# A change to a kernel

A Trainium2 kernel in Tile for eight cores. Each change is traced through the code before it is run; then its result is given, and at the end why.

## The inputs

From the reference program:

~~~python
kernel_name = 'mk_conv_seq_d2_conv_nchw384_93e2cc'
def setup_float32(seed: int = 0):
    np.random.seed(seed)
    _w = jnp.asarray
    def _rec_inputs():
        import jax
        import jax.numpy as jnp
        _gk = jax.random.key(0)
        x = 7.572e-06 + 1 * jax.random.normal(jax.random.fold_in(_gk, 1), (32, 384, 28, 28), jnp.float32)
        return x
    x = _rec_inputs()
    def _L0_conv_setup():
        import jax, jax.numpy as jnp
        import numpy as np
        C = 384
        H = 4 * C
        EPS_LN = 1e-06
        EPS_GRN = 1e-06
        key = jax.random.key(0)
        ks = jax.random.split(key, 8)
        x = jax.random.normal(ks[0], (32, C, 28, 28), dtype=jnp.float32)
        dw_w = jax.random.normal(ks[1], (C, 1, 7, 7), dtype=jnp.float32) * 0.02
        dw_b = jnp.zeros((C,), dtype=jnp.float32)
        ln_g = jnp.ones((C,), dtype=jnp.float32)
        ln_b = jnp.zeros((C,), dtype=jnp.float32)
        w1 = jax.random.normal(ks[2], (C, H), dtype=jnp.float32) * 0.02
        b1 = jnp.zeros((H,), dtype=jnp.float32)
        grn_g = jnp.zeros((H,), dtype=jnp.float32)
        grn_b = jnp.zeros((H,), dtype=jnp.float32)
        w2 = jax.random.normal(ks[3], (H, C), dtype=jnp.float32) * 0.02
        b2 = jnp.zeros((C,), dtype=jnp.float32)
        return {'x': x, 'dw_w': dw_w, 'dw_b': dw_b, 'ln_g': ln_g, 'ln_b': ln_b, 'w1': w1, 'b1': b1, 'grn_g': grn_g, 'grn_b': grn_b, 'w2': w2, 'b2': b2}
    _L0_conv_all = _L0_conv_setup()
    _L0_conv_in = {k: v for k, v in _L0_conv_all.items() if k in ('dw_w', 'dw_b', 'ln_g', 'ln_b', 'w1', 'b1', 'grn_g', 'grn_b', 'w2', 'b2', )}
    del _L0_conv_all
    def _L1_conv_setup():
        import jax, jax.numpy as jnp
        import numpy as np
        B, C, H, W_SP = (32, 384, 64, 64)
        R = 8
        STD = 0.02
        key = jax.random.key(0)
        ks = jax.random.split(key, 6)
        return {'x': jax.random.normal(ks[0], (B, C, H, W_SP), dtype=jnp.float32), 'W1': jax.random.normal(ks[1], (R, C), dtype=jnp.float32) * STD, 'W2_1': jax.random.normal(ks[2], (R, C // R), dtype=jnp.float32) * STD, 'W2_2': jax.random.normal(ks[3], (R,), dtype=jnp.float32) * STD, 'W3': jax.random.normal(ks[4], (R, C), dtype=jnp.float32) * STD, 'Wfc': jax.random.normal(ks[5], (C, 3 * R), dtype=jnp.float32) * STD}
    _L1_conv_all = _L1_conv_setup()
    _L1_conv_in = {k: v for k, v in _L1_conv_all.items() if k in ('W1', 'W2_1', 'W2_2', 'W3', 'Wfc', )}
    del _L1_conv_all
    return {
        "x": x,
        "L0_conv_dw_w": _L0_conv_in["dw_w"],
        "L0_conv_dw_b": _L0_conv_in["dw_b"],
        "L0_conv_ln_g": _L0_conv_in["ln_g"],
        "L0_conv_ln_b": _L0_conv_in["ln_b"],
        "L0_conv_w1": _L0_conv_in["w1"],
        "L0_conv_b1": _L0_conv_in["b1"],
        "L0_conv_grn_g": _L0_conv_in["grn_g"],
        "L0_conv_grn_b": _L0_conv_in["grn_b"],
        "L0_conv_w2": _L0_conv_in["w2"],
        "L0_conv_b2": _L0_conv_in["b2"],
        "L1_conv_W1": _L1_conv_in["W1"],
        "L1_conv_W2_1": _L1_conv_in["W2_1"],
        "L1_conv_W2_2": _L1_conv_in["W2_2"],
        "L1_conv_W3": _L1_conv_in["W3"],
        "L1_conv_Wfc": _L1_conv_in["Wfc"],
    }
def setup_inputs():
    return {k: jnp.asarray(v).astype(jnp.bfloat16) for k, v in setup_float32(0).items()}
~~~

## The kernel

This version passes the check below.

~~~python
from concourse import mybir, bass, masks
from concourse.libnrt import PhysicalAddress, get_dma_mask_from_physical, logical_to_physical_core_id
BF = mybir.dt.bfloat16
F32 = mybir.dt.float32
U32 = mybir.dt.uint32
ET = mybir.EngineType
ACT = mybir.ActivationFunctionType
ALU = mybir.AluOpType
AX = mybir.AxisListType
G8 = [list(range(8))]
def input_shard_spec():
    a = ("core_a", "core_b", "hbm")
    return {"L0_conv_dw_w": (a, None, None, None), "L0_conv_dw_b": (a,)}
def kernel(tc, ins, outs):
    nc = tc.nc
    x, out = ins["x"], outs[0]
    xf = x[:, :, :, :].rearrange("n c h w -> n c (h w)")
    of = out[:, :, :, :].rearrange("n c h w -> n c (h w)")
    pid_s = nc.sync.partition_id()
    T0 = logical_to_physical_core_id(0, 0)
    MASK = [0] + [get_dma_mask_from_physical(logical_to_physical_core_id(r, 0), T0) for r in range(1, 8)]
    with (
        tc.sbuf_pool(name="per", bufs=1) as per,
        tc.tile_pool(name="dr", bufs=1, space=bass.MemoryType.DRAM) as dr,
        tc.sbuf_pool(name="lnp", bufs=2) as lnp,
        tc.sbuf_pool(name="lny", bufs=1) as lny,
        tc.psum_pool(name="pmm", bufs=2) as pmm,
        tc.psum_pool(name="pm2", bufs=1) as pm2,
        tc.psum_pool(name="psm", bufs=2) as psm,
        tc.manual_schedule(engines={ET.PE, ET.DVE, ET.Activation, ET.Pool, ET.SP}),
    ):
        vs = dr.tile([48, 640], BF, name="vs")
        yrt = per.tile([128, 10976], BF, name="yrt")
        yr = [yrt[:, 2688 * k:2688 * k + 2688].rearrange("p (r b c) -> p r b c", r=8, b=7) for k in range(4)]
        xrt = per.tile([128, 4, 3, 784], BF, name="xrt")
        xres = [xrt[:, k, :, :] for k in range(4)]
        ident = per.tile([128, 128], BF, name="ident")
        sel = per.tile([128, 112], BF, name="sel")
        neghalf = per.tile([128, 7], F32, name="neghalf")
        warm = per.tile([128, 1], F32, name="warm")
        half = per.tile([128, 12], F32, name="half")
        ones = per.tile([128, 128], F32, name="ones")
        w1 = per.tile([128, 3, 1536], BF, name="w1")
        w2 = per.tile([128, 12, 384], BF, name="w2")
        b2t = per.tile([128, 5], F32, name="b2t")
        prm = per.tile([128, 45], F32, name="prm")
        gbb = per.tile([128, 12], BF, name="gbb")
        b1, gg = prm[:, 0:12], prm[:, 12:24]
        big = [0]
        def bank2():
            big[0] = (big[0] + 1) % 3
            if big[0]:
                return pmm.tile([128, 2, 512], F32, name="pm", tag="mm")
            return pm2.tile([128, 2, 512], F32, name="pn", tag="m2")
        lng, lnb, b2 = prm[:, 36:39], prm[:, 39:42], prm[:, 42:45]
        aT = per.tile([128, 3, 3, 8], BF, name="aT")
        fc = per.tile([128, 3, 24], BF, name="fc")
        fcT = per.tile([8, 3, 384], BF, name="fcT")
        scl = per.tile([8, 3], F32, name="scl")
        w22 = per.tile([8, 1], BF, name="w22")
        pv = per.tile([48, 128], BF, name="pv")
        aW = per.tile([8, 3, 384], BF, name="aW")
        w21 = per.tile([8, 48], BF, name="w21")
        def ln_stats(k):
            st = lnp.tile([128, 7, 6], F32, name="st")
            mv = lnp.tile([128, 7, 2], F32, name="mv")
            rs = lnp.tile([128, 7], F32, name="rs")
            for b in range(7):
                nc.vector.bn_stats(out=st[:, b, :], in_=yr[k][:, :, b, :])
                yield
            for b in range(7):
                nc.vector.bn_aggr(out=mv[:, b, :], in_=st[:, b, :])
            nc.vector.tensor_scalar_add(rs[:], mv[:, :, 1], 1e-6)
            nc.gpsimd.tensor_tensor(out=rs[:, 0:4], in0=rs[:, 0:4], in1=neghalf[:, 0:4], op=ALU.pow)
            nc.gpsimd.tensor_tensor(out=rs[:, 4:7], in0=rs[:, 4:7], in1=neghalf[:, 4:7], op=ALU.pow)
            yield mv, rs
        def ln_norm(k, mv, rs):
            yn = lny.tile([128, 7, 8, 48], BF, name="yn")
            for b in range(7):
                nc.vector.tensor_scalar(out=yn[:, b, :, :], in0=yr[k][:, :, b, :], scalar1=mv[:, b, 0:1], scalar2=rs[:, b:b + 1],
                                        op0=ALU.subtract, op1=ALU.mult)
            return yn
        def ln_t(yn, ynT, i, dve, pt=None):
            ynf = yn[:].rearrange("p b r c -> p b (r c)")
            (b0, nb_), j = ((0, 4), (4, 3))[i // 3], i % 3
            if pt is None:
                pt = psm.tile([128, 448], F32, name="pt2", tag="s")
            for b in range(nb_):
                nc.tensor.matmul(pt[:, 112 * b:112 * b + 112], ynf[:, b0 + b, 128 * j:128 * j + 128], sel[:], start=True, stop=True)
            o, i_ = ynT[:, j, 112 * b0:112 * (b0 + nb_)], pt[:, 0:112 * nb_]
            if dve:
                nc.vector.tensor_scalar(out=o, in0=i_, scalar1=lng[:, j:j + 1], scalar2=lnb[:, j:j + 1], op0=ALU.mult, op1=ALU.add)
            else:
                nc.scalar.activation(out=o, in_=i_, func=ACT.Identity, bias=lnb[:, j:j + 1], scale=lng[:, j:j + 1])
        early = tc.sbuf_pool(name="early", bufs=1)
        with early as ea, tc.collective(replica_groups=G8, shared_outs=yr, sems=3, stream="x") as cx:
            dw = ea.tile([48, 7, 7], BF, name="dw")
            dwb = ea.tile([48, 1], BF, name="dwb")
            vt = ea.tile([48, 640], BF, name="vt")
            xr = [ea.tile([96, 4, 784], BF, name=f"xr{k}") for k in range(4)]
            TG = (16, 16, 16)
            T = [ea.tile([113, n, 384], BF, name=f"T{i}") for i, n in enumerate(TG)]
            TC = [(T[i], c) for i, n in enumerate(TG) for c in range(n)]
            xTf = [ea.tile([113, 336 * n], BF, name=f"xT{i}") for i, n in enumerate((8, 8, 8, 8))]
            xT = [v[:].rearrange("p (c n b) -> p c n b", c=48, b=7) for v in xTf]
            ys = [ea.tile([128, n, 7, 48], BF, name=f"y{i}") for i, n in enumerate((8, 8, 8, 8))]
            junk = ea.tile([128, 512], BF, name="junk")
            one = ea.tile([128, 1], BF, name="one")
            v0 = vs[:]
            def load_x(k, n2, eng, pid):
                eng.dma_start(out=xr[k][48 * n2:48 * n2 + 48, :, :],
                              in_=xf[8 * k + n2:8 * k + 8:2, bass.ds(pid * 48, 48), :].rearrange("m c f -> c m f"))
            def load_T(i, hi, eng):
                c0 = sum(TG[:i])
                src = bass.AP(v0.tensor, v0.offset + c0 * 640 + 128, [[1, 28], [640, TG[i]], [1, 256]])
                eng.dma_start(out=T[i][28 * hi:28 * hi + 28, :, 128 - 32 * hi:384 - 32 * hi], in_=src)
            def load_Tb(i, eng):
                c0 = sum(TG[:i])
                eng.dma_start(out=T[i][112:113, :, 128:256], in_=vs[c0:c0 + TG[i], 512:640].unsqueeze(0))
            def clear_T(i, eng):
                for e0, e1 in ((0, 128), (288, 384)):
                    eng.memset(T[i][0:112, :, :].bitcast(F32)[:, :, e0 // 2:e1 // 2], 0.0)
            nc.sync.dma_start(out=dw[:], in_=ins["L0_conv_dw_w"][:, 0, :, :])
            nc.scalar.dma_start(out=dwb[:], in_=ins["L0_conv_dw_b"][:].unsqueeze(1))
            nc.vector.memset(warm[:], 0.0)
            nc.vector.memset(one[:], 1.0)
            nc.vector.memset(junk[:].bitcast(F32), 0.0)
            nc.vector.memset(vt[:, 0:512].bitcast(F32), 0.0)
            clear_T(0, nc.vector)
            nc.vector.tensor_copy(vt[:, 156:156 + 224].rearrange("p (i j) -> p i j", j=32)[:, :, 0:7], dw[:])
            nc.vector.tensor_copy(vt[:, 512:640], dwb[:].to_broadcast([48, 128]))
            clear_T(1, nc.vector)
            nc.vector.memset(xTf[0][96:113, :].bitcast(U32), 0x3F803F80)
            masks.make_identity(nc, ident[:])
            clear_T(2, nc.gpsimd)
            nc.scalar.activation(out=warm[:], in_=warm[:], func=ACT.Gelu)
            def spin(n):
                p = bank2()
                for _ in range(n):
                    nc.tensor.matmul(p[:, 0, :], junk[:, 0:128], junk[:], start=True, stop=True)
            load_x(0, 0, nc.sync, pid_s)
            nc.scalar.copy(xTf[1][96:113, :], one[96:113, :].to_broadcast([17, 2688]))
            nc.sync.dma_start(out=vs[:], in_=vt[:])
            load_x(0, 1, nc.sync, pid_s)
            load_x(1, 0, nc.sync, pid_s)
            load_x(1, 1, nc.sync, pid_s)
            for i in range(3):
                for hi in range(4):
                    load_T(i, hi, nc.sync)
            for k in range(2, 4):
                load_x(k, 0, nc.sync, pid_s)
                load_x(k, 1, nc.sync, pid_s)
            r0 = 0
            for nm, n in (("b1", 12), ("grn_g", 12), ("grn_b", 12), ("ln_g", 3), ("ln_b", 3), ("b2", 3)):
                nc.gpsimd.dma_start(out=pv[r0:r0 + n, :], in_=ins["L0_conv_" + nm][:].rearrange("(j p) -> j p", p=128))
                r0 += n
            for i in range(3):
                load_Tb(i, nc.gpsimd)
            nc.gpsimd.memset(sel[:], 1.0)
            nc.gpsimd.affine_select(out=sel[:].rearrange("p (a b) -> p a b", a=4), in_=sel[:].rearrange("p (a b) -> p a b", a=4),
                                    pattern=[[32, 4], [1, 28]], compare_op=ALU.is_equal, fill=0.0, base=-127, channel_multiplier=1)
            nc.gpsimd.memset(neghalf[:], -0.5)
            nc.gpsimd.memset(half[:], 0.5)
            nc.gpsimd.memset(b2t[:], 0.0)
            nc.gpsimd.memset(ones[:], 1.0)
            nc.gpsimd.memset(scl[:], 1.0)
            nc.gpsimd.dma_start(out=fc[:], in_=ins["L1_conv_Wfc"][:, :].rearrange("(j p) r -> p j r", p=128))
            nc.gpsimd.dma_start(out=aW[:, 0, :], in_=ins["L1_conv_W1"][:, :])
            nc.gpsimd.dma_start(out=aW[:, 2, :], in_=ins["L1_conv_W3"][:, :])
            nc.gpsimd.dma_start(out=w21[:], in_=ins["L1_conv_W2_1"][:, :])
            nc.gpsimd.dma_start(out=w22[:], in_=ins["L1_conv_W2_2"][:].unsqueeze(1))
            def xpose(k, m):
                if m % 2:
                    pt = psm.tile([128, 512], F32, name="px", tag="s")[0:112, :]
                else:
                    pt = bank2()[0:112, 0, :]
                pt = pt.bitcast(BF)[:, 0:672].rearrange("p (b c) -> p b c", b=7)
                for b in range(7):
                    nc.tensor.transpose(pt[:, b, :], xr[k][:, m, 112 * b:112 * b + 112], ident[0:96, 0:96])
                o = xT[k][0:112, :, 2 * m:2 * m + 2, :]
                o, i_ = o.rearrange("p c n b -> p n c b"), pt.rearrange("p b (n c) -> p n c b", n=2)
                if m % 2 == 0 and k < 3:
                    nc.vector.tensor_copy(o, i_)
                else:
                    nc.scalar.copy(o, i_)
            def conv(o, c, i):
                Tc, cc = TC[c]
                xc = xT[i][:, c, :, :]
                nc.tensor.matmul(o, Tc[:, cc, 128:256], xc, start=True, stop=False)
                nc.tensor.matmul(o[:, :, 0:6], Tc[0:112, cc, 256:384], xc[0:112, :, 1:7], start=False, stop=False)
                nc.tensor.matmul(o[:, :, 1:7], Tc[0:112, cc, 0:128], xc[0:112, :, 0:6], start=False, stop=True)
            def convp(i, c0):
                split = i < 2 and c0 == 32
                pc = None if split else bank2()
                for g in range(2):
                    pg = psm.tile([128, 512], F32, name="pc", tag="s")[:, 0:448] if split else pc[:, g, 0:448]
                    c1 = c0 + 8 * g
                    for ci in range(8):
                        conv(pg[:, 56 * ci:56 * ci + 56].rearrange("p (n b) -> p n b", b=7), c1 + ci, i)
                    o, i_ = ys[i][:, :, :, c1:c1 + 8].rearrange("p n b c -> p c (n b)"), pg.rearrange("p (c m) -> p c m", c=8)
                    if i == 1:
                        nc.vector.tensor_copy(o, i_)
                    else:
                        nc.scalar.copy(o, i_)
            def exch(k, src, sem):
                return cx.remote_dma_broadcast_einops(yr[k].rearrange("p r b c -> p r (b c)"), src.rearrange("p s b c -> p s (b c)"),
                                                      remote_sem=sem, rearrange="R p S e -> S p R e")
            def prep(i):
                if i == 0:
                    pp = psm.tile([128, 45], BF, name="pp", tag="s")
                    nc.tensor.transpose(pp[:], pv[0:45, :], ident[0:45, 0:45])
                    nc.vector.tensor_copy(prm[:], pp[:])
                    nc.vector.tensor_copy(gbb[:], pp[:, 24:36])
                elif i == 4:
                    pa = psm.tile([128, 3, 3, 8], BF, name="pa", tag="s")
                    for s in range(3):
                        for j in range(3):
                            nc.tensor.transpose(pa[:, s, j, :], aW[:, s, 128 * j:128 * j + 128], ident[0:8, 0:8])
                    nc.vector.tensor_copy(aT[:], pa[:])
                else:
                    s = i - 1
                    pf = psm.tile([8, 3, 128], BF, name="pf", tag="s")
                    for j in range(3):
                        nc.tensor.transpose(pf[:, j, :], fc[:, j, 8 * s:8 * s + 8], ident[:])
                    nc.vector.tensor_copy(fcT[:, s, :].rearrange("p (j c) -> p j c", j=3), pf[:])
            spin(11)
            for k in range(2):
                for m in range(4):
                    xpose(k, m)
            spin(3)
            am = aW[:, 1, :].rearrange("p (r g) -> p r g", g=48)
            nc.gpsimd.tensor_copy(am, w21[:].unsqueeze(1).to_broadcast([8, 8, 48]))
            nc.gpsimd.affine_select(out=am, in_=am, pattern=[[-1, 8], [0, 48]], compare_op=ALU.is_equal, fill=0.0, base=0, channel_multiplier=1)
            nc.gpsimd.tensor_copy(scl[:, 1:2], w22[:])
            for i in range(2, 4):
                nc.gpsimd.memset(xTf[i][96:113, :].bitcast(U32), 0x3F803F80)
            for c0 in range(0, 32, 16):
                convp(0, c0)
                convp(1, c0)
            prep(0)
            convp(0, 32)
            n0 = exch(0, ys[0][:], cx.sems[0])
            convp(1, 32)
            n1 = exch(1, ys[1][:], cx.sems[1])
            pid_g = nc.gpsimd.partition_id()
            nc.gpsimd.dma_start(out=w1[:], in_=ins["L0_conv_w1"][:, :].rearrange("(j p) f -> p j f", p=128))
            nc.gpsimd.dma_start(out=w2[:], in_=ins["L0_conv_w2"][:, :].rearrange("(j p) f -> p j f", p=128))
            for k in range(4):
                nc.gpsimd.dma_start(out=xres[k], in_=xf[bass.ds(pid_g + 8 * k, 1), :, :].rearrange("n (j c) f -> c (n j) f", j=3))
            for k, m in ((2, 0), (2, 1), (2, 2), (2, 3), (3, 0), (3, 1)):
                xpose(k, m)
            convp(2, 0)
            xpose(3, 2)
            xpose(3, 3)
            cx.wait_inc(cx.sems[0], n0, acquire=[yr[0]])
            r = list(ln_stats(0))[-1]
            cx.wait_inc(cx.sems[1], n1, acquire=[yr[1]])
            st1 = ln_stats(1)
            for _ in range(3):
                next(st1)
            yn = ln_norm(0, *r)
            yT = lnp.tile([128, 3, 784], BF, name="ynT")
            convp(2, 16)
            convp(2, 32)
            n2 = exch(2, ys[2][:], cx.sems[2])
            convp(3, 0)
            convp(3, 16)
            ln_t(yn, yT, 0, True)
            ln_t(yn, yT, 1, True)
            convp(3, 32)
            for i in range(2, 6):
                ln_t(yn, yT, i, i % 2 == 0, bank2()[:, 0, :] if i > 3 else None)
            n2 += exch(3, ys[3][:], cx.sems[2])
            cx.wait_inc(cx.sems[2], n2, acquire=[yr[2], yr[3]])
        with (
            tc.sbuf_pool(name="late", bufs=2, reuse_waits="tile") as la,
            tc.sbuf_pool(name="gp", bufs=9, reuse_waits="tile") as gp,
            tc.sbuf_pool(name="zp", bufs=5, reuse_waits="tile") as zp,
            tc.sbuf_pool(name="land", bufs=1, reuse_waits="tile") as lp,
        ):
            lda = [lp.tile([128, 7, 784], BF, name=f"ld{j}")[:] for j in range(3)]
            ldb = [yrt[:, 0:5488], yrt[:, 5488:10976], xrt[:, 0:3, :, :].rearrange("p k j f -> p (k j f)")[:, 0:5488]]
            ldb = [v.rearrange("p (n f) -> p n f", n=7) for v in ldb]
            ja = lp.tile([128, 784], BF, name="ja")
            jd = lp.tile([128, 784], BF, name="jd")
            LAG = (3, 3, 5, 5)
            SQA = ((1, 3, 5, 8), (2, 3, 4, 6, 7, 8), (2, 3, 4, 6, 7, 8), (2, 3, 4, 6, 10))
            G = [[None] * 4 for _ in range(4)]
            ss = [None] * 4
            w2s = [None] * 4
            z = [[None] * 3 for _ in range(4)]
            stt = [None] * 4
            pm = [None]
            pend = []
            mid = {}
            PX = ((0, 400), (400, 656), (656, 784))
            zsteps = set()
            def mlp1(k, f, ynT):
                if f == 0:
                    ss[k] = la.tile([128, 12], F32, name="ss")
                if f % 3 == 0:
                    G[k][f // 3] = gp.tile([128, 3, 784], BF, name="G")
                g = G[k][f // 3][:, f % 3, :]
                p = bank2() if k == 0 else pmm.tile([128, 2, 512], F32, name="pm", tag="mm")
                for h, j in [(h, j) for h in range(2) for j in range(3)] if (k, f) == (0, 0) else [(h, j) for j in range(3) for h in range(2)]:
                    nc.tensor.matmul(p[:, h, 0:392], w1[:, j, 128 * f:128 * f + 128], ynT[:, j, 392 * h:392 * h + 392],
                                     start=(j == 0), stop=(j == 2))
                nc.scalar.activation(out=g.rearrange("p (h q) -> p h q", h=2), in_=p[:, :, 0:392], func=ACT.Gelu, bias=b1[:, f:f + 1], scale=1.0)
                if f in SQA[k]:
                    nc.scalar.activation(out=ja[:], in_=g, func=ACT.Square, accum_out=ss[k][:, f:f + 1])
                else:
                    pend.append(lambda: nc.vector.tensor_tensor_reduce(out=jd[:], in0=g, in1=g, scale=1.0, scalar=0.0, op0=ALU.mult, op1=ALU.add,
                                                                       accum_out=ss[k][:, f:f + 1]))
            def grn_pow(k, gx, f0, f1):
                if 0 not in gx:
                    gx[0] = la.tile([128, 12], F32, name="gx")
                nc.gpsimd.tensor_tensor(out=gx[0][:, f0:f1], in0=ss[k][:, f0:f1], in1=half[:, f0:f1], op=ALU.pow)
            def grn(k, gx):
                pg = psm.tile([128, 12], F32, name="pg", tag="s")
                nc.tensor.matmul(pg[:], ones[:], gx[:], start=True, stop=True)
                mg = la.tile([128, 1], F32, name="mg")
                nc.vector.tensor_reduce(out=mg[:], in_=pg[:], axis=AX.X, op=ALU.add)
                nc.vector.tensor_scalar(out=mg[:], in0=mg[:], scalar1=1.0 / 1536, scalar2=1e-6, op0=ALU.mult, op1=ALU.add)
                nc.vector.reciprocal(mg[:], mg[:])
                sc = la.tile([128, 12], F32, name="sc")
                nc.vector.scalar_tensor_tensor(out=sc[:], in0=gx[:], scalar=mg[:], in1=gg, op0=ALU.mult, op1=ALU.mult)
                nc.vector.tensor_scalar_add(sc[:], sc[:], 1.0)
                w2s[k] = la.tile([128, 12, 384], BF, name="w2s")
                def scale(f0, f1):
                    for f in range(f0, f1):
                        nc.vector.tensor_scalar(out=w2s[k][:, f, :], in0=w2[:, f, :], scalar1=sc[:, f:f + 1], scalar2=None, op0=ALU.mult)
                scale(0, 9 if k == 3 else 12)
                if k == 3:
                    at(12 * 4 + 6, lambda: scale(9, 12))
            def p2(k, j):
                if (k, j) in ((2, 2), (3, 1), (3, 2)):
                    return pmm.tile([128, 2, 512], F32, name="pm", tag="mm")
                return pm2.tile([128, 2, 512], F32, name="pn", tag="m2")
            def mlp2(k, c):
                j, q = c // 4, c % 4
                if c == 0:
                    stt[k] = la.tile([128, 3, 5], F32, name="stt")
                if q == 0:
                    pm[0] = p2(k, j)
                p = pm[0]
                if (k, j) == (3, 2):
                    if q > 1:
                        pm[0] = p2(3, 3 - q) if q == 3 else p2(3, 1)
                    a, b = PX[max(q - 1, 0)]
                    for f in (range(6 * q, 6 * q + 6) if q < 2 else range(12)):
                        nc.tensor.matmul(pm[0][:, 0, 0:b - a], w2s[k][:, f, 128 * j:128 * j + 128], G[k][f // 3][:, f % 3, a:b],
                                         start=(f == 0), stop=(f == 11))
                    return
                for i, (f, h) in enumerate([(f, h) for f in range(3 * q, 3 * q + 3) for h in range(2)]):
                    if (k, c, i) in mid:
                        mid[k, c, i]()
                    nc.tensor.matmul(p[:, h, 0:392], w2s[k][:, f, 128 * j:128 * j + 128], G[k][f // 3][:, f % 3, 392 * h:392 * h + 392],
                                     start=(f == 0), stop=(f == 11))
            def stat_dve(k, j):
                z[k][j] = zp.tile([128, 784], F32, name="z")
                zj = z[k][j][:]
                if (k, j) != (3, 2):
                    nc.vector.tensor_tensor_reduce(out=zj.rearrange("p (h q) -> p h q", h=2), in0=pm[0][:, :, 0:392],
                                                   in1=xres[k][:, j, :].rearrange("p (h q) -> p h q", h=2), scale=1.0,
                                                   scalar=-3.0e38, op0=ALU.add, op1=ALU.max, accum_out=stt[k][:, 1, j:j + 1])
                    nc.vector.tensor_reduce(out=stt[k][:, 2, j:j + 1], in_=zj, axis=AX.X, op=ALU.min)
            def stat_act(k, j):
                nc.scalar.activation(out=ja[:], in_=z[k][j][:], func=ACT.Copy, scale=1.0 / 784, accum_out=stt[k][:, 0, j:j + 1])
            def stat_px(h):
                a, b = PX[h]
                zh, t = z[3][2][:, a:b], stt[3]
                src, dst = 2 + h, (3, 4, 2)[h]
                nc.vector.tensor_tensor_reduce(out=zh, in0=pm[0][:, 0, 0:b - a], in1=xres[3][:, 2, a:b], scale=1.0,
                                               scalar=t[:, 1, src:src + 1] if h else -3.0e38, op0=ALU.add, op1=ALU.max,
                                               accum_out=t[:, 1, dst:dst + 1])
                nc.scalar.activation(out=ja[:, a:b], in_=zh, func=ACT.Copy, scale=1.0 / 784, accum_out=t[:, 0, dst:dst + 1])
                nc.vector.tensor_scalar(out=jd[:, a:b], in0=zh, scalar1=0.0, scalar2=t[:, 2, src:src + 1] if h else 3.0e38, op0=ALU.add, op1=ALU.min,
                                        accum_out=t[:, 2, dst:dst + 1])
            def gate_a(k):
                sb = la.tile([128, 3, 5], BF, name="sb")
                n = 5 if k == 3 else 3
                nc.vector.tensor_tensor(out=sb[:, :, 0:n], in0=stt[k][:, :, 0:n], in1=b2t[:, 0:n].unsqueeze(1).to_broadcast([128, 3, n]), op=ALU.add)
                pc = psm.tile([128, 8], F32, name="pcm", tag="s")
                for s in range(3):
                    m = n if s == 0 else 3
                    for j in range(m):
                        nc.tensor.matmul(pc[0:8, s:s + 1], aT[:, s, min(j, 2), :], sb[:, s, j:j + 1], start=(j == 0), stop=(j == m - 1))
                cb = la.tile([8, 3], BF, name="cb")
                nc.vector.tensor_tensor(out=cb[:], in0=pc[0:8, 0:3], in1=scl[:], op=ALU.mult)
                return cb
            def gate_b(k, cb):
                pl = psm.tile([128, 8], F32, name="pl", tag="s")
                for j in range(3):
                    for s in range(3):
                        nc.tensor.matmul(pl[:, j:j + 1], fcT[:, s, 128 * j:128 * j + 128], cb[:, s:s + 1], start=(s == 0), stop=(s == 2))
                lg = la.tile([128, 3], F32, name="lg")
                nc.vector.tensor_tensor(out=lg[:], in0=pl[:, 0:3], in1=b2t[:, 0:3], op=ALU.add)
                if k < 2:
                    nc.vector.tensor_scalar(out=lg[:], in0=lg[:], scalar1=0.5, scalar2=None, op0=ALU.mult)
                return lg, [la.tile([128, 784], BF, name=f"o{j}") for j in range(3)]
            def sigm(k, j, lg, o):
                zj = z[k][j][:]
                if k < 2:
                    nc.scalar.activation(out=zj, in_=zj, func=ACT.Tanh, bias=lg[:, j:j + 1], scale=0.5)
                    return
                for a, b in ((0, 392), (392, 784)) if (k, j) == (3, 0) else ((0, 784),):
                    nc.scalar.activation(out=o[j][:, a:b], in_=zj[:, a:b], func=ACT.Sigmoid, bias=lg[:, j:j + 1], scale=1.0)
            def affine(k, j, o):
                nc.vector.tensor_scalar(out=o[j][:], in0=z[k][j][:], scalar1=0.5, scalar2=0.5, op0=ALU.mult, op1=ALU.add)
            def gather(k, o):
                ld = ldb if k == 2 else lda
                ns = (3, 3, 4, 5)[k]
                if k == 3:
                    parts = [(0, 0, 392, 0), (0, 392, 784, 0), (1, 0, 784, 1), (2, 0, 392, 2), (2, 392, 784, 3)]
                else:
                    parts = [(j, 0, 784, j) for j in range(3)]
                with tc.collective(replica_groups=G8, shared_outs=ld, sems=ns, stream=f"g{k % 2}", alternate_barrier_sems=True) as cg:
                    for arm in tc.SwitchCoreId([ET.Pool, ET.SP], n=128):
                        rank = arm.logical % 8
                        base = arm.logical - rank
                        t0 = PhysicalAddress.from_phys(logical_to_physical_core_id(base, 0), node_id=0)
                        mask = get_dma_mask_from_physical(arm.pa.phys, t0.phys)
                        if rank:
                            for j, a, b, sm in parts:
                                cg.remote_dma(ld[j][:, rank - 1, a:b], o[j][:, a:b], remote_sem=cg.sems[ns - 1 if k > 1 and rank == 1 else sm],
                                              pid=t0.pnc, routing_id=t0.rid, dma_engine_mask=mask)
                        else:
                            cg.wait_entry_barrier(synchronizes=ld)
                            for j in range(3):
                                nc.sync.dma_start(out=of[8 * k, 128 * j:128 * j + 128, :], in_=o[j][:])
                            def store(j, r0, r1, a, b):
                                nc.sync.dma_start(out=of[8 * k + r0:8 * k + r1, 128 * j:128 * j + 128, a:b].rearrange("n c f -> c n f"),
                                                  in_=ld[j][:, r0 - 1:r1 - 1, a:b])
                            n = [get_dma_mask_from_physical(logical_to_physical_core_id(base + r, 0), t0.phys).bit_count() for r in range(8)]
                            r0 = 1
                            if k > 1:
                                r0 = 2
                                cg.wait_inc(cg.sems[ns - 1], len(parts) * n[1], acquire=[ld[j][:, 0:1, :] for j in range(3)])
                                for j in range(3):
                                    store(j, 1, 2, 0, 784)
                            for i, (j, a, b, sm) in enumerate(parts):
                                if i + 1 < len(parts) and parts[i + 1][3] == sm:
                                    continue
                                m = sum(p[3] == sm for p in parts)
                                a = 0 if m > 1 else a
                                cg.wait_inc(cg.sems[sm], m * sum(n[r0:8]), acquire=[ld[j][:, r0 - 1:7, a:b]])
                                store(j, r0, 8, a, b)
            hooks = {}
            def at(t, fn):
                hooks.setdefault(t, []).append(fn)
            LN = {}
            def sched_ln(k, t0, n, t1, t2):
                def start():
                    LN[k] = [st1 if k == 1 else ln_stats(k), None, None, None]
                def stat_step():
                    LN[k][1] = next(LN[k][0])
                def norm():
                    LN[k][2] = ln_norm(k, *LN[k][1])
                    LN[k][3] = lnp.tile([128, 3, 784], BF, name="ynT")
                at(t0, start)
                for i in range(5 if k == 1 else 8):
                    at(t0 + i // n, stat_step)
                at(t1, norm)
                for i in range(6):
                    zsteps.add(t2 + i // 2)
                    at(t2 + i // 2, lambda i=i: ln_t(LN[k][2], LN[k][3], i, i % 2 == 0))
            LN[0] = [None, None, None, yT]
            for i, t in ((1, 0), (2, 4), (3, 11), (4, 13)):
                at(t, lambda i=i: prep(i))
            sched_ln(1, 0, 8, 3, 7)
            for k in range(4):
                e = 12 * (k + 1)
                gx = {}
                for f0, f1, t0 in ((0, 6, 7), (6, 9, 10), (9, 11, 11), (11, 12, 11)):
                    at(e - 12 + t0, lambda k=k, gx=gx, f0=f0, f1=f1: grn_pow(k, gx, f0, f1))
                at(e + 1, lambda k=k, gx=gx: grn(k, gx[0]))
                d0 = e + LAG[k]
                for j in range(3):
                    if (k, j) != (3, 2):
                        at(d0 + 4 * j + 3, lambda k=k, j=j: stat_dve(k, j))
                        zsteps.add(d0 + 4 * j + 3)
                        at(d0 + 4 * j + 4, lambda k=k, j=j: stat_act(k, j))
                    else:
                        at(d0 + 4 * j + 1, lambda: (stat_dve(3, 2), stat_px(0)))
                        at(d0 + 4 * j + 2, lambda: stat_px(1))
                        at(d0 + 4 * j + 3, lambda: stat_px(2))
                if k < 2:
                    sched_ln(k + 2, e + 3, 2, e + 7, e + 8)
                g0 = d0 + (13, 13, 13, 12)[k]
                ob = {}
                def ga(k=k, ob=ob):
                    ob[0] = gate_a(k)
                def gb(k=k, ob=ob):
                    ob[1] = gate_b(k, ob[0])
                if k == 2:
                    mid[3, 1, 5] = ga
                    mid[3, 2, 2] = gb
                else:
                    at(g0, ga)
                    at(g0 + (k < 3), gb)
                for j in range(3):
                    at(d0 + (14, 14, 14, 12)[k] + j * (k < 2), lambda k=k, j=j, ob=ob: sigm(k, j, *ob[1]))
                    if k < 2:
                        at(d0 + 15 + j, lambda k=k, j=j, ob=ob: affine(k, j, ob[1][1]))
                at(d0 + (17, 17, 14, 12)[k], lambda k=k, ob=ob: gather(k, ob[1][1]))
            at(12 * 4 + 2, lambda: nc.scalar.activation(out=warm[:], in_=warm[:], func=ACT.Sigmoid))
            for t in range(12 * 5 + LAG[3] + 1):
                if t < 48:
                    mlp1(t // 12, t % 12, LN[t // 12][3][:])
                if t not in zsteps:
                    while pend:
                        pend.pop(0)()
                for k in range(4):
                    if 0 <= t - 12 * (k + 1) - LAG[k] < 12:
                        mlp2(k, t - 12 * (k + 1) - LAG[k])
                if t == 12:
                    pb2 = psm.tile([128, 16], F32, name="pb2", tag="s")
                    for j in range(3):
                        for f in range(12):
                            nc.tensor.matmul(pb2[:, j:j + 1], w2[:, f, 128 * j:128 * j + 128], gbb[:, f:f + 1], start=(f == 0), stop=(f == 11))
                    nc.vector.tensor_tensor(out=b2t[:, 0:3], in0=pb2[:, 0:3], in1=b2, op=ALU.add)
                for fn in hooks.get(t, ()):
                    fn()
                while pend:
                    pend.pop(0)()
~~~

## The check

Each version is built for the chip and then run in the instruction-level simulator with its race detector on. The run must end, and the outputs must be finite and agree with the reference within bounds. A version can fail by a data race, a semaphore race, a deadlock, NaN or inf, wrong values, a read of memory that it has not written, or a refusal by the build. The simulator fills memory that was never written with NaN and refuses most reads of bytes that still belong to an earlier tile. Tile gives a tile its slot at its first write; tiles of one tag take their slots in the order in which the code first writes them, while other ready work may be reordered; a deadlock over slots is found when the kernel is built.

## Change 1, to the kernel above

~~~diff
--- before.py
+++ after.py
@@ -17,6 +17,7 @@
     xf = x[:, :, :, :].rearrange("n c h w -> n c (h w)")
     of = out[:, :, :, :].rearrange("n c h w -> n c (h w)")
     pid_s = nc.sync.partition_id()
+    pid_a = nc.scalar.partition_id()
     T0 = logical_to_physical_core_id(0, 0)
     MASK = [0] + [get_dma_mask_from_physical(logical_to_physical_core_id(r, 0), T0) for r in range(1, 8)]
     with (
@@ -139,9 +140,9 @@
                 for _ in range(n):
                     nc.tensor.matmul(p[:, 0, :], junk[:, 0:128], junk[:], start=True, stop=True)
             load_x(0, 0, nc.sync, pid_s)
+            load_x(0, 1, nc.scalar, pid_a)
             nc.scalar.copy(xTf[1][96:113, :], one[96:113, :].to_broadcast([17, 2688]))
             nc.sync.dma_start(out=vs[:], in_=vt[:])
-            load_x(0, 1, nc.sync, pid_s)
             load_x(1, 0, nc.sync, pid_s)
             load_x(1, 1, nc.sync, pid_s)
             for i in range(3):
@@ -190,15 +191,13 @@
                 nc.tensor.matmul(o[:, :, 0:6], Tc[0:112, cc, 256:384], xc[0:112, :, 1:7], start=False, stop=False)
                 nc.tensor.matmul(o[:, :, 1:7], Tc[0:112, cc, 0:128], xc[0:112, :, 0:6], start=False, stop=True)
             def convp(i, c0):
-                split = i < 2 and c0 == 32
-                pc = None if split else bank2()
+                pc = bank2()
+                for ci in range(16):
+                    conv(pc[:, ci // 8, 56 * (ci % 8):56 * (ci % 8) + 56].rearrange("p (n b) -> p n b", b=7), c0 + ci, i)
                 for g in range(2):
-                    pg = psm.tile([128, 512], F32, name="pc", tag="s")[:, 0:448] if split else pc[:, g, 0:448]
                     c1 = c0 + 8 * g
-                    for ci in range(8):
-                        conv(pg[:, 56 * ci:56 * ci + 56].rearrange("p (n b) -> p n b", b=7), c1 + ci, i)
-                    o, i_ = ys[i][:, :, :, c1:c1 + 8].rearrange("p n b c -> p c (n b)"), pg.rearrange("p (c m) -> p c m", c=8)
-                    if i == 1:
+                    o, i_ = ys[i][:, :, :, c1:c1 + 8].rearrange("p n b c -> p c (n b)"), pc[:, g, 0:448].rearrange("p (c m) -> p c m", c=8)
+                    if g == 0 and i < 2:
                         nc.vector.tensor_copy(o, i_)
                     else:
                         nc.scalar.copy(o, i_)
@@ -283,7 +282,7 @@
             ldb = [v.rearrange("p (n f) -> p n f", n=7) for v in ldb]
             ja = lp.tile([128, 784], BF, name="ja")
             jd = lp.tile([128, 784], BF, name="jd")
-            LAG = (3, 3, 5, 5)
+            LAG = (4, 4, 5, 5)
             SQA = ((1, 3, 5, 8), (2, 3, 4, 6, 7, 8), (2, 3, 4, 6, 7, 8), (2, 3, 4, 6, 10))
             G = [[None] * 4 for _ in range(4)]
             ss = [None] * 4
@@ -507,7 +506,7 @@
             for t in range(12 * 5 + LAG[3] + 1):
                 if t < 48:
                     mlp1(t // 12, t % 12, LN[t // 12][3][:])
-                if t not in zsteps:
+                if t not in zsteps or t % 12 == 11:
                     while pend:
                         pend.pop(0)()
                 for k in range(4):
~~~

### Trace

1. Hunks in order.
 (a) `pid_a = nc.scalar.partition_id()`: a new register value on Activation.
 (b) `load_x(0, 1, ...)` moves from the SP queue to the Activation queue and is issued earlier. It touches `xr[0][48:96]`.
 (c) `convp`: the `split` path through `psm` tag "s" goes. All 16 channels go into one `bank2()` tile (two banks), then come two copies, g=0 on DVE for i<2 and the rest on ACT. It touches tags mm, m2, s and `ys[i]`.
 (d) `LAG` for k=0,1 goes from 3 to 4. It shifts mlp2, stats, gates, sigm, affine and gather, plus slots of `G`, `w2s`, `z`, `stt`, `o*`, `lda`.
 (e) The pre-mlp2 drain of `pend` also runs when `t % 12 == 11`.

2. Hunk (a)+(b). Is the register used on its own engine? `load_x(0, 1, nc.scalar, pid_a)` issues through `eng.dma_start` with `bass.ds(pid * 48, 48)`, and pid comes from `nc.scalar`, so yes. The DMA is a bf16 to bf16 plain copy, legal on an Activation (HWDGE) queue. Destination partitions are 48..95, and the SP copy covers 0..47, so the two are disjoint. The reader is `nc.tensor.transpose(..., xr[k][:, m, ...])` over all 96 partitions. It needs both completions, and Tile derives both from the tile accesses. The source `x` is only read. Each of the 48 partitions has 4 rows of 784. This count is far from 65,535 descriptors per engine.

3. Neighbours of that DMA on ACT: the Gelu on `warm` before, `nc.scalar.copy(xTf[1][96:113, :], ...)` after. Neither touches `xr[0]`. `one` is set on DVE earlier in the text. Nothing on SP relied on the moved load, since `vs` and `vt` are separate. Closed.

4. Hunk (c), indices. ci=0: bank 0, columns 0..55. ci=7: bank 0, 392..447. ci=8: bank 1, 0..55. ci=15: bank 1, 392..447. Channels are c0+ci. The copy of g reads `pc[:, g, 0:448]` as 8 by 56 and writes channels c0+8g .. c0+8g+7. For c0=32, g=1 this gives 40..47, the last of 48. `TC[c]` has 48 entries. The mapping is correct.

5. Accumulation bits. Does a later `start=True` in the same bank hurt an open group? Each `conv` issues start, middle and stop before the next ci. The Trainium skill's PSUM page says a `first_mm` matmul clears bits over the bank, not data, and only an open group would be damaged. Finished columns keep their values. The second matmul writes columns of `o` set by the first of the same conv, so it adds. Closed.

6. Two readers of one tile. DVE reads bank 0 (g=0) and ACT reads bank 1 (g=1) for i<2. The PSUM page raises a collision only for one bank and quadrant, and these are different banks. PE runs its 16 convs in program order, and each copy depends on the convs of its own bank. DVE takes one PSUM input and writes bf16 into SBUF, which is legal.

7. `ys[i]` now has writers on two engines, interleaved by 8-channel chunks, disjoint bytes. The reader is `exch(0, ys[0][:], ...)` over the whole tile. Does it wait for both engines? Its source covers all six writes, and Tile tracks each access. Any conservative overlap between DVE and ACT writes only adds order. Closed.

8. Rotation of `bank2()`. Six convps for i<2 now call it, two of which used "s" before, so the rotation of `big` shifts. Can a tile outlive its slot? Every `bank2()` user (spin, even xpose, convp, ln_t with i>3, mlp1 at k==0) is finished by its copy before the function returns. A later taker thus waits only on earlier instructions in each queue. mlp1 with k=0 ends at t=11, and the first mlp2 tile on m2 is now at t=16. No cycle. PSUM stays 4+2+2 = 8 banks. The two `tag="s"` slots lose only immediate uses, and `px` still sizes that tag to a bank.

9. Hunk (d), mlp2 windows. k=0: t=16..27. k=1: 28..39. k=2: 41..52. k=3: 53..64. There is no overlap, so the shared `pm[0]` is safe if stat_dve comes before the next q==0. For k=0, tiles start at 16, 20, 24 and `stat_dve` runs at 19, 23, 27. For k=1: 28, 32, 36 against 31, 35, 39. The hook runs after mlp2 in the same t. Holds.

10. `w2s`, two slots: grn runs at 13, 25, 37, 49. `w2s[2]` at 37 reuses `w2s[0]`, last read at 27. `w2s[3]` at 49 reuses `w2s[1]`, last read at 39. Writer k=0 at 13 precedes its first read at 16.

11. `G`, nine slots: tile m is first written at t=3m and reuses m-9. Tile 9 at t=27 takes tile 0, last read by c=8 at t=24. Tile 10 at 30 takes tile 1, read at 25. Tile 12 at 36 takes tile 3, read at 27. Tile 13 at 39 takes tile 4, last read at 28+8=36. Tile 14 at 42 takes tile 5, read at 37. Tile 15 at 45 takes tile 6, read at 38. mlp1 comes before mlp2 within a t, yet every margin is at least three steps. No slot deadlock.

12. `z`, five slots, allocated at 19, 23, 27, 31, 35, 39, 44, 48, 52, 56, 60, 62. z12 at 39 takes z00, last read by affine at 31. z20 at 44 takes z01 (32). z21 at 48 takes z02 (33). z22 at 52 takes z10 (43). z30 at 56 takes z11 (44). z31 at 60 takes z12 (45). z32 at 62 takes z20 (sigm at 55). Closed.

13. Gates. k=0: stat_act at 20, 24, 28, ga 29, gb 30, sigm 30..32, affine 31..33, gather 33. k=1: stat_act to 40, ga 41, gb 42, sigm 42..44, affine 43..45, gather 45. At t=30 gb is registered before sigm, and at 33 affine before gather. `stt[2]` is first written at 44 and takes `stt[0]`, read at 29. `o*` of k=2 (55) takes those of k=0, sent by gather 33. `lda` reuse, gather 33 then 45, sits behind the entry barrier of the second gather. `ldb` aliases `yrt`, last read by ln_norm(3) at 31, and `xres` for k≤2, last at 52, before gather 55.

14. Pool around gather(0) at 33: ln pow for k=3 at 30 and `grn_pow(2,0,6)` at 31 come before, `grn_pow(2,6,9)` at 34 after. The remote sends on Pool wait on all cores of the group, whose gathers need only earlier work. No cycle.

15. Does the shift break the `ss` producer? `grn_pow(k, 11..12)` runs as a hook at t=e-1: 11, 23, 35, 47. Square f=11 is not in `SQA`, so it sits in `pend`. zsteps now contain 23 (stat_dve(0,1)) and 35 (stat_dve(1,1)). With the old condition the pow would come before the write of `ss[:, 11]`, a never-written read. Hunk (e) closes it: at t%12==11 the drain runs before the hooks. Columns 9 and 10 drain at the end of t=9 or 10 at the latest, column 8 by t=8 against hook t=e-2, columns 0..5 by t=5 against e-5.

16. The early drain at 23 and 35 puts one `jd` write ahead of mlp2. It reads `g`, just written by Gelu, and writes `ss`, live. At t=59 the list is empty. Harmless.

17. Weighing: the riskiest new access is the read of `ss[k][:, 11:12]` at t=23 and 35, closed by `if t not in zsteps or t % 12 == 11:`. Second is the mixed-engine evacuation of `pc`, which lands in separate banks. No fault was found. The forecast is a pass, with residual risk in the unseen Activation register path and the collective timing.

Verdict before the run: it passes the check (chance of passing: 91 in 100).

### Result

The version passed the check.

## Why change 1 passed

A near version read memory that it had not written, or went out of bounds:

~~~text
concourse.bass_interp.WorkerFailure: Worker process crashed during simulation: 2 (exit code 1), 3 (exit code 1), 5 (exit code 1), 6 (exit code 1)
Worker 2 raised RuntimeError: Attempt to read data for sbuf tensor ss_1302 (id: 68) accessed memory that's uninitialized
(The other workers' errors are in this exception's `raised`, and on stderr.)
~~~

From that version to this one:

~~~diff
--- before.py
+++ after.py
@@ -18,4 +18,5 @@
     of = out[:, :, :, :].rearrange("n c h w -> n c (h w)")
     pid_s = nc.sync.partition_id()
+    pid_a = nc.scalar.partition_id()
     T0 = logical_to_physical_core_id(0, 0)
     MASK = [0] + [get_dma_mask_from_physical(logical_to_physical_core_id(r, 0), T0) for r in range(1, 8)]
@@ -140,7 +141,7 @@
                     nc.tensor.matmul(p[:, 0, :], junk[:, 0:128], junk[:], start=True, stop=True)
             load_x(0, 0, nc.sync, pid_s)
+            load_x(0, 1, nc.scalar, pid_a)
             nc.scalar.copy(xTf[1][96:113, :], one[96:113, :].to_broadcast([17, 2688]))
             nc.sync.dma_start(out=vs[:], in_=vt[:])
-            load_x(0, 1, nc.sync, pid_s)
             load_x(1, 0, nc.sync, pid_s)
             load_x(1, 1, nc.sync, pid_s)
@@ -191,13 +192,11 @@
                 nc.tensor.matmul(o[:, :, 1:7], Tc[0:112, cc, 0:128], xc[0:112, :, 0:6], start=False, stop=True)
             def convp(i, c0):
-                split = i < 2 and c0 == 32
-                pc = None if split else bank2()
+                pc = bank2()
+                for ci in range(16):
+                    conv(pc[:, ci // 8, 56 * (ci % 8):56 * (ci % 8) + 56].rearrange("p (n b) -> p n b", b=7), c0 + ci, i)
                 for g in range(2):
-                    pg = psm.tile([128, 512], F32, name="pc", tag="s")[:, 0:448] if split else pc[:, g, 0:448]
                     c1 = c0 + 8 * g
-                    for ci in range(8):
-                        conv(pg[:, 56 * ci:56 * ci + 56].rearrange("p (n b) -> p n b", b=7), c1 + ci, i)
-                    o, i_ = ys[i][:, :, :, c1:c1 + 8].rearrange("p n b c -> p c (n b)"), pg.rearrange("p (c m) -> p c m", c=8)
-                    if i == 1:
+                    o, i_ = ys[i][:, :, :, c1:c1 + 8].rearrange("p n b c -> p c (n b)"), pc[:, g, 0:448].rearrange("p (c m) -> p c m", c=8)
+                    if g == 0 and i < 2:
                         nc.vector.tensor_copy(o, i_)
                     else:
@@ -508,5 +507,5 @@
                 if t < 48:
                     mlp1(t // 12, t % 12, LN[t // 12][3][:])
-                if t not in zsteps:
+                if t not in zsteps or t % 12 == 11:
                     while pend:
                         pend.pop(0)()
~~~

The version passes because column 11 of `ss[k]` is written before Pool reads it.

The sum of squares for f=11 is in no `SQA` list, so it waits in `pend`. Its reader is the hook `grn_pow` on columns 11:12 at t = 11, 23, 35 and 47. With `LAG` 4 for k = 0 and 1, `stat_dve(0, 1)` falls on 23 and `stat_dve(1, 1)` on 35, and both steps enter `zsteps`. With `LAG` 3 they were 22 and 34, so `if t not in zsteps:` drained at 23 and 35 before the hooks. In the new version `or t % 12 == 11` does that.

The near version already has the new `LAG` but not that clause. There the drain comes only after the hooks, so the pow is traced ahead of the only write of its column. The message names `ss_1302` as uninitialized. It does not name the instruction pair; likely it is the pow at t=23 on `ss[1]`. The other lines that differ do not touch `ss`.

The rule comes from the code and the message: a dependency runs from an earlier traced write, so a read traced first has nothing to wait for. The chip was not run with the near version.

The trace in hindsight. Step 15 decided it: it found 23 and 35 in `zsteps` and named the never-written read that the near version reports.

Step 8 is false in part: "Every `bank2()` user (spin, ...) is finished by its copy before the function returns". `spin` issues only matmuls into its tile and has no copy; those matmuls precede any later taker's matmuls on the same TensorE queue, so the conclusion stands.

The recounted mlp2 windows, `G`, `z` and `w2s` slots and gate times agree with the code. The pass settles, for the simulator, the doubts over the Activation-queue load, the `bank2()` rotation and the gather timing. Step 14 rests on the builder's placing of collective waits, which is only partly printed.

To carry over. When a change shifts a schedule constant that also fills a set deciding when deferred writes are emitted, list the steps newly in that set and check that each deferred write is still emitted before any hook in that step that reads it.
